# A change to a kernel

A Trainium2 kernel in raw Bass. Each change is traced through the code before it is run; then its result is given, and at the end why.

## The inputs

From the reference program:

~~~python
kernel_name = 'mk_early_fusion_d2_tok_img768_r4_f39c64'
~~~

The reference program's inputs, by name, type and shape:

~~~text
x: float32 [2, 3, 64, 64]
txt: float32 [2, 32, 192]
L0_tok_W0: float32 [64, 48]
L0_tok_b0: float32 [64]
L0_tok_W1: float32 [64, 192]
L0_tok_b1: float32 [64]
L0_tok_W2: float32 [64, 768]
L0_tok_b2: float32 [64]
L0_tok_Wf: float32 [192, 192]
L0_tok_bf: float32 [192]
L0_tok_idx0: int32 [4096]
L0_tok_idx1: int32 [1024]
L0_tok_idx2: int32 [256]
L0_attn_Wq: float32 [192, 192]
L0_attn_Wk: float32 [192, 192]
L0_attn_Wv: float32 [192, 192]
L0_attn_Wo: float32 [192, 192]
L0_ffn_Wg: float32 [3, 192]
L0_ffn_W1: float32 [3, 192, 768]
L0_ffn_b1: float32 [3, 768]
L0_ffn_W2: float32 [3, 768, 192]
L0_ffn_b2: float32 [3, 192]
L1_attn_W_qkv: float32 [192, 576]
L1_attn_b_qkv: float32 [576]
L1_attn_W_proj: float32 [192, 192]
L1_attn_b_proj: float32 [192]
L1_ffn_w1: float32 [192, 96]
L1_ffn_b1: float32 [96]
L1_ffn_w2: float32 [96, 8]
L1_ffn_b2: float32 [8]
L1_ffn_down_w: float32 [8, 192, 256]
L1_ffn_down_b: float32 [8, 256]
L1_ffn_up_w: float32 [8, 256, 192]
L1_ffn_gamma: float32 [192]
L1_ffn_beta: float32 [192]
~~~

## The kernel

This version passes the check below. Parts that the changes do not touch are left out, as marked.

~~~python
from contextlib import ExitStack
import concourse.bass as bass
from concourse import mybir
F32 = mybir.dt.float32
BF16 = mybir.dt.bfloat16
I32 = mybir.dt.int32
U32 = mybir.dt.uint32
ALU = mybir.AluOpType
ACT = mybir.ActivationFunctionType
AX = mybir.AxisListType
NB = 2
P = 128
IMG, TXT = 256, 32
T = IMG + TXT
TP = 3 * P
SIZES = (P, P, TXT)
D = 192
HF = D // 2
NH, HD = 12, 16
HPG = 4
NG = NH // HPG
VW = 32
F0 = 768
NF = F0 // P
E0 = 3
E1, D1 = 8, 256
G1 = 96
# ... lines 28 to 30 left out
CAUSAL = sum(KEYW)
TILES = 2 * NH + NG
SW = T + 2
# ... lines 34 to 120 left out
def experts1(b):
    out = norm(3, b) + [("gate1", b)]
    for e in range(0, E1, ZG):
# ... lines 124 to 208 left out
        elif name == "tile" and args[1] == PROBS and args[2] > 0:
            keys += [("pt", args[0], args[2] - 1)]
        elif name == "drain" and args[1] == GT:
            keys += [("pt", args[0], GT - 1)]
        elif name == "part":
            keys += [("s1", args[0], args[1] + k) for k in range(args[2])]
    return {key: (n % RING, n // RING) for n, key in enumerate(keys)}
def fusion_program(nc, a, out):
    USES = plan_banks()
    COUNTED = counted_by()
    ctx = ExitStack()
    with ctx:
        def sb(name, shape, dt=F32):
            return ctx.enter_context(nc.sbuf_tensor(name, shape, dt))
        sems = {}
        def sem(*name):
            if name not in sems:
                sems[name] = ctx.enter_context(nc.semaphore("_".join(map(str, name))))
            return sems[name]
        ident = sb("ident", [P, P])
        ones_row = sb("ones_row", [1, P])
        ones_col = sb("ones_col", [P, 1])
        mask = sb("mask", [P, CAUSAL])
        iota8 = sb("iota8", [P, E1])
        idx = sb("idx", [P, 42], I32)
# ... lines 234 to 241 stand in the diff
        b_v = sb("b_v", [P, D])
        b_o = sb("b_o", [P, D])
# ... lines 244 to 250 stand in the diff
        b_z = sb("b_z", [P, E1, 2])
        gamma = sb("gamma", [P, D])
        beta = sb("beta", [P, D])
        pool_sb = sb("score_store", [P, NB, TILES * SW])
        scores = pool_sb[:].rearrange("p b (t n) -> p b t n", t=TILES)
        used = [0, 0]
        def share(b, parts, *shape):
            n = 1
            for k in shape:
                n *= k
            at = used[b]
            used[b] += n
            assert used[b] <= TILES * SW
            letters = "abcd"[0:len(shape)]
            return pool_sb[0:parts, b, at:at + n].rearrange(
                f"p ({' '.join(letters)}) -> p {' '.join(letters)}", **dict(zip(letters, shape)))
        picks = sum(PICKS)
        rows = share(1, P, picks, 2 * P).bitcast(I32)
        near = share(1, P, picks, 2 * P)
        chosen = near
        low = share(1, P, 2 * GROUP).bitcast(I32)
        low_is = share(1, P, 2 * GROUP, LO)
        pixels = share(1, P, PIX, LO)
# ... lines 274 to 280 stand in the diff
        patch1 = share(0, P, 8, NB * 12)
        patch2 = share(0, P, 2, NB * 48)
        seq0 = share(0, P, 2, NB, 48)
        seq1 = share(0, P, NB, 96)
        seq2 = share(0, P, NB, 96)
        t0 = share(0, 48, 2, NB, P)
        t1 = share(0, 96, NB, 2, 64)
        t2 = share(0, 96, NB, 8, 16)
        o1 = share(0, 64, NB, 64)
        o2 = share(0, 16, NB, 64)
        y_a = share(0, P, 2, NB, P)
        y_b = share(0, 64, 2, NB, P)
        w_tok1 = share(0, 96, 2, 64)
        w_tok2 = share(0, 96, 8, 64)
        w_tok0 = share(0, 48, 64)
        b_f = share(0, P, D)
        wf_a = share(0, P, D)
        wf_b = share(0, 64, D)
        interp1 = share(0, 64, IMG)
# ... lines 300 to 306 stand in the diff
        moments = sb("moments", [P, NB, 3, 2])
        var = sb("var", [P, NB, 3])
        std = sb("std", [P, NB, 3])
# ... lines 310 to 316 stand in the diff
        own_rows = sb("own_rows", [P, HPG, TXT])
        vals = sb("vals", [P, NB, 3, NH, VW])
        y_sb = sb("y_sb", [P, 2, TP])
        den = sb("den", [P, 2, 3, HPG])
        rden = sb("rden", [P, 2, 3, HPG])
        att = sb("att", [P, NB, 3, D])
        attT = sb("attT", [HF, NB, 2, TP])
        lg0 = sb("lg0", [1, NB, 8])
        top0 = sb("top0", [1, NB, 8])
        arg0 = sb("arg0", [1, NB, 8], U32)
        neg0 = sb("neg0", [1, NB])
        exp0 = sb("exp0", [1, NB, E0])
        sum0 = sb("sum0", [1, NB])
        wt0 = sb("wt0", [1, NB])
        wcol0 = sb("wcol0", [P, NB])
        xmean = sb("xmean", [HF, NB, 2])
        smax = sb("smax", [P, NB, TILES])
        nbias = sb("nbias", [P, NB, TILES])
        thr = sb("thr", [P, NB, TILES])
        key_var = sb("key_var", [P, NG, HPG])
        squares = zT[:, 0:NG, 0, :]
        last_squares = zT[:, 0:NG, 1, 0:P]
        bracket = sb("bracket", [P, NB, 3, 2, TILES])
        side = sb("side", [P, 2, TILES])
        diff = sb("diff", [P, NB, 2, 2, TILES])
        factor = sb("factor", [P, 3])
# ... lines 343 to 353 left out
        ps = sb("ps", [P, PR, TP])
        sq = sb("sq", [P, SQR, CAUSAL])
        psT = sb("psT", [P, PTR, TP])
        gT = sb("gT", [G1, NB, TP])
        lg1 = sb("lg1", [P, NB, 3, E1])
        max1 = sb("max1", [P, NB, 3])
        e1 = sb("e1", [P, NB, 3, E1])
# ... lines 361 to 364 left out
        hit = sb("hit", [P, NB, 2, 3, E1])
        w1 = sb("w1", [P, NB, 3, E1])
# ... lines 367 to 374 left out
        def filled(eng, *key):
            k, n = USES[key]
            eng.wait_ge(bank_full[k], n + 1)
            return banks[:, k, :]
        def emptied(eng, *key):
            k, n = USES[key]
            eng.wait_ge(bank_free[k], n + 1)
        def free_of(*key):
            return bank_free[USES[key][0]]
        def parts_done(n):
            return n // GT * len(parts_of_group()) + part_of(n % GT) + 1
        def outputs_made(eng, n):
            b, e = divmod(n, E1)
            if b == 0:
                eng.wait_ge(sem("out1_ready"), 2 * (e + 1))
            else:
                filled(eng, "up1", b, e, 1)
        block = ctx.enter_context(nc.Block())
        row_parts = ((0, 2), (2, HALFWAY), (HALFWAY, picks))
        LOADS = [
            ("idx", [(idx, "idx")]),
            ("rows0", [(mid, "mid"), (rows[:, 0:2], a["rows"][:, 0:2])]),
            ("pixels", [(iota_lo[:, 0, :], "iota_lo"), (pixels, "pixels")]),
            ("rows1", [(rows[:, 2:HALFWAY], a["rows"][:, 2:HALFWAY])]),
            ("rows2", [(rows[:, HALFWAY:picks], a["rows"][:, HALFWAY:picks])]),
# ... lines 400 to 410 stand in the diff
        def loaded(eng, group):
            eng.wait_ge(sem("loaded", group), N_LOADS[group])
        @block.sync
        def _(sp):
            for group, items in LOADS:
                for dst, name in items:
                    sp.dma_start(dst[:], a[name] if isinstance(name, str) else name).then_inc(sem("loaded", group), 16)
                if group == "pixels":
                    sp.wait_ge(sem("resid_zero"), 1)
                    for b in range(NB):
                        sp.dma_start(resid[0:TXT, b, 2, :], a["txt"][b]).then_inc(sem("text_in"), 16)
            for b in range(NB):
                sp.wait_ge(sem("expert_known", b), 1)
                e = sp.value_load(arg0[0:1, b, 0:1], min_val=0, max_val=E0 - 1)
                one = bass.ds(e, 1)
# ... lines 426 to 432 stand in the diff
                if b:
                    filled(sp, "down0", b - 1, 1)
                sp.dma_start(w_dn0, a["w_dn0"][one, :, :, :].rearrange("e p c n -> (e p) c n")).then_inc(sem("down_in", b), 16)
# ... lines 436 to 442 stand in the diff
                sp.dma_start(out[b, 0:IMG, :].rearrange("(c p) d -> p c d", p=P), fin[:, b, 0:2, :]).then_inc(sem("stored"), 16)
                sp.dma_start(out[b, IMG:T, :], fin[0:TXT, b, 2, :]).then_inc(sem("stored"), 16)
            sp.wait_ge(sem("stored"), 64)
        @block.gpsimd
        def _(pool):
            pool.memset(resid[:, :, 2, :], 0.0).then_inc(sem("resid_zero"), 1)
            pool.memset(ident[:], 0.0).then_inc(sem("ident"), 1)
            pool.wait_ge(sem("ident"), 1)
            pool.affine_select(out=ident[:], in_=ident[:], compare_op=ALU.not_equal, fill=1.0, base=0,
                               pattern=[[-1, P]], channel_multiplier=1).then_inc(sem("ident"), 1)
            loaded(pool, "idx")
            def gather(dst, src, col, done):
                pool.indirect_dma_start(out=dst, out_offset=None, in_=src,
                                        in_offset=bass.IndirectOffsetOnAxis(ap=idx[:, col:col + 1], axis=0)).then_inc(done, 16)
            for k in range(8):
                gather(patch1[:, k, :], a["x1"], 32 + k, sem("patch1_in"))
            for k in range(2):
                gather(patch2[:, k, :], a["x2"], 40 + k, sem("patch2_in"))
            for gh in range(2):
                for s in range(2 * PICKS[gh], GROUP):
                    gather(patch0[:, gh, s, :], a["x0"], 16 * gh + s, sem("patch0_in", gh))
            pool_steps = [0]
            def step(ins):
                pool_steps[0] += 1
                ins.then_inc(sem("pool_step"), 1)
# ... lines 468 to 475 left out
            def first_guess(i):
# ... lines 477 to 479 left out
                mean = scores[:, b, cs, T]
# ... lines 481 to 514 left out
            def spread_last(b):
                loaded(pool, "att1")
# ... lines 517 to 541 left out
            def sub(i, t):
# ... lines 543 to 545 left out
                pool.tensor_tensor(w, scores[:, i // NG, (i % NG) * GT + t, 0:T], w, ALU.subtract).then_inc(sem("pool_subs"), 1)
            def add_to_residual(row, i, b):
                pool.wait_ge(sem("xhat_ready", i, b), 3)
                r = resid[:, b, :, :]
                pool.tensor_tensor(r, r, row[:].unsqueeze(1).to_broadcast([P, 3, D]), ALU.add).then_inc(sem("resid_plus", i, b), 1)
            for name, *args in ORDER:
# ... lines 552 to 558 left out
                elif name == "gate1":
                    b, = args
                    loaded(pool, "ffn1")
# ... lines 562 to 567 left out
                    deviations(*args)
                elif name == "leave":
                    i, k = args
                    if k == 0:
                        first_guess(i)
                    elif k in ACT_COUNTS:
                        draw_in(i, k - 1)
                elif name == "finish":
                    deviation(4, *args)
        @block.scalar
        def _(act):
            def out_of(ins, *key):
                ins.then_inc(free_of(*key), 1)
            def image():
                act.wait_ge(sem("ones_set"), 1)
                for n, (start, stop) in enumerate(row_parts):
                    loaded(act, f"rows{n}")
                    act.activation(near[:, start:stop], rows[:, start:stop], ACT.Square, bias=mid[:]).then_inc(sem("near_ready"), 1)
                p = filled(act, "o2")
                out_of(act.activation(o2.rearrange("p b n -> p (b n)"), p[0:16, 0:NB * 64], ACT.Copy), "o2")
                for gh in range(2):
                    pt = filled(act, "t0", gh)
                    out_of(act.activation(t0[:, gh, :, :].rearrange("p b n -> p (b n)"), pt[0:48, 0:NB * P], ACT.Copy), "t0", gh)
                    for b in range(NB):
                        py = filled(act, "y", gh, b)
                        act.activation(y_a[:, gh, b, :], py[:, 0:P], ACT.Identity, bias=b_tok01[:, 0:1]).then_inc(sem("y_a_ready"), 1)
# ... lines 594 to 600 stand in the diff
                p = filled(act, "qk", i, b, j)
                if i == 0:
                    ins = act.activation(keys[:, b, j - NG, 0:T], p[:, 0:T], ACT.Copy)
                else:
                    act.wait_ge(sem("b_q_ready"), 1)
                    ins = act.activation(queries[:, b, j, :], p[:, 0:T], ACT.Identity, scale=0.25 * TINY, bias=b_q[:, j:j + 1])
                out_of(ins, "qk", i, b, j)
            def square(b, h):
                n = b * NH + h
                p = filled(act, "s0", b, h)
                if n >= SQR:
                    act.wait_ge(sem("sq_used"), (n - SQR) // HPG + 1)
                out_of(act.activation(sq[:, n % SQR, :], p[:, 0:CAUSAL], ACT.Square, scale=0.25, bias=ones_col[:, 0:1]), "s0", b, h)
            def expert_weight(b):
                act.wait_ge(sem("expert_known", b), 1)
                act.activation(exp0[:, b, :], lg0[:, b, 0:E0], ACT.Exp, bias=neg0[:, b:b + 1],
                               accum_out=sum0[:, b:b + 1]).then_inc(sem("sum0_ready", b), 1)
            def hidden0(b, f):
                if f == 0:
                    act.wait_ge(sem("up_bias_in", b), 16)
                    if b:
                        filled(act, "down0", b - 1, 1)
                p = filled(act, "up0", b, f)
                out_of(act.activation(hid0[:, f, :], p[:, 0:T], ACT.Gelu, bias=b_up0[:, b, f:f + 1]), "up0", b, f)
            def exp_tile(i, t):
# ... lines 626 to 629 left out
                act.activation(es[:, n % PR, :], scores[:, b, at, 0:T], ACT.Exp, scale=1.0 / TINY,
                               bias=nbias[:, b, at:at + 1]).then_inc(sem("es_ready"), 1)
            def turn_tile(i, t):
# ... lines 633 to 636 left out
                out_of(act.activation(psT[:, n % PTR, :], p[:, 0:TP], ACT.Copy), "pt", i, t)
            def y_copy(i, b, g):
# ... lines 639 to 645 left out
                act.activation(y_sb[:, i, 0:T], y_bank[i], ACT.Copy).then_inc(sem("y_copied", i), 1)
            signs_made = [0]
            def sign_tile(i, t):
# ... lines 649 to 651 left out
                act.activation(signs[:, n % 2, :], scores[:, b, at, 0:T], ACT.Sign, scale=-1.0, bias=bracket[:, b, 0, 0, at:at + 1],
                               accum_out=bracket[:, b, 0, 1, at:at + 1]).then_inc(sem("act_counted"), 1)
                signs_made[0] += 1
            def gate1(b):
                p = filled(act, "gate1", b)
                out_of(act.activation(gT[:, b, 0:T], p[0:G1, 0:T], ACT.Gelu, bias=b_g1[:, 0:1]), "gate1", b)
# ... lines 658 to 660 left out
            def hidden1(b, e):
                n = b * E1 + e
                for c in range(2):
# ... lines 664 to 666 left out
                    out_of(act.activation(zT[:, n % ZG, c, :], p[:, 0:T], ACT.Gelu, bias=b_z[:, e, c:c + 1]), "z", b, e, c)
            for name, *args in ORDER:
                if name == "image":
                    image()
                elif name == "turn":
                    half_out(xT, "turn", *args)
# ... lines 673 to 711 left out
        def _(pe):
# ... lines 713 to 728 left out
            def image():
# ... lines 730 to 742 left out
                loaded(pe, "tok")
# ... lines 744 to 765 left out
                pe.wait_ge(sem("seq0_ready"), gh + 1)
                p = bank("t0", gh)
                for b in range(NB):
                    mm = pe.transpose(p[0:48, b * P:(b + 1) * P], seq0[:, gh, b, :], ident[:])
                full(mm, "t0", gh)
            def levels(gh):
                half = slice(gh * P, gh * P + P)
                emptied(pe, "t0", gh)
                for b in range(NB):
                    p = bank("y", gh, b)
                    pe.matmul(p[0:64, 0:P], w_tok0[:], t0[:, gh, b, :], start=True, stop=True)
                    pe.matmul(p[64:128, 0:P], o1[:, b, :], interp1[:, half], start=True, stop=True)
                    full(pe.matmul(p[0:64, P:2 * P], o2[:, b, :], interp2[:, half], start=True, stop=True), "y", gh, b)
            def fuse(gh):
                for b in range(NB):
                    p = bank("h", gh, b)
                    emptied(pe, "y", gh, b)
                    pe.matmul(p[:, 0:D], y_a[:, gh, b, :], wf_a[:], start=True, stop=False)
                    full(pe.matmul(p[:, 0:D], y_b[:, gh, b, :], wf_b[:], start=False, stop=True), "h", gh, b)
            def turn(src, name, i, b):
                for kc in range(2):
                    p = bank(name, i, b, kc)
                    for c in range(3):
                        mm = pe.transpose(p[0:HF, c * P:(c + 1) * P], src[:, b, c, kc * HF:(kc + 1) * HF], ident[:])
                    full(mm, name, i, b, kc)
            def turned(i, b):
# ... lines 792 to 797 stand in the diff
                        n = SIZES[c]
                        mm = pe.matmul(p[0:HF, kc:kc + 1], xhat[0:n, b, c, kc * HF:(kc + 1) * HF], ones_col[0:n, :],
                                       start=(c == 0), stop=(c == 2))
                full(mm, "token_sum", i, b)
            def qk_step(i, b, j):
                loaded(pe, f"att{i}")
                turned(2 * i, b)
                p = bank("qk", i, b, j)
                for kc in range(2):
                    mm = pe.matmul(p[:, 0:T], w_qk[i][:, kc, j, :], xT[:, b, kc, 0:T], start=(kc == 0), stop=(kc == 1))
                full(mm, "qk", i, b, j)
            def tokens_by(name, i, b, srcT, weights):
                for part in range(2):
                    p = bank(name, i, b, part)
                    for c in ((0, 1), (2,))[part]:
                        m = SIZES[c]
                        at = D * (c % 2)
                        for kc in range(2):
# ... lines 816 to 821 stand in the diff
                tokens_by("proj", i, b, attT, w_o)
            def scores0(b, g):
                if g == 0:
                    pe.wait_ge(sem("pads_set"), 1)
                    for j in range(2 * NG):
                        emptied(pe, "qk", 0, b, j)
                heads = [(hh, bank("s0", b, g * HPG + hh)) for hh in range(HPG)]
                for c in range(3):
                    for hh, p in heads:
                        r = 32 * hh
                        mm = pe.matmul(p[:, KEYAT[c]:KEYAT[c] + KEYW[c]], keys[r:r + 32, b, g, c * P:(c + 1) * P],
                                       queries[r:r + 32, b, g, c * P:T], start=True, stop=True, tile_position=(r, 0))
                        if c == 2:
                            full(mm, "s0", b, g * HPG + hh)
            def values0(b, g):
                if g == 0:
                    for part in range(2):
                        emptied(pe, "v", 0, b, part)
                n = (b * NG + g) * HPG
                if n:
                    pe.wait_ge(sem("y_copied", 0), n // HPG)
                pe.wait_ge(sem("pm_ready"), n + HPG)
                for kc in range(3):
                    for hh in range(HPG):
                        r = VW * hh
                        mm = pe.matmul(y_bank[0][r:r + VW, kc * P:T], vals[:, b, kc, g * HPG + hh, :],
# ... lines 848 to 856 left out
            def route0(b):
                loaded(pe, "ffn0")
# ... lines 859 to 867 left out
            def up0(b, f):
                if f == 0:
                    turned(1, b)
# ... lines 871 to 873 left out
                for kc in range(2):
                    mm = pe.matmul(p[:, 0:T], w_up0[:, kc, f * P:(f + 1) * P], xT[:, b, kc, 0:T], start=(kc == 0), stop=(kc == 1))
# ... lines 876 to 953 left out
            def gate1(b):
                loaded(pe, "ffn1")
                turned(3, b)
                p = bank("gate1", b)
                for kc in range(2):
                    mm = pe.matmul(p[0:G1, 0:T], w_g1[:, kc, :], xT[:, b, kc, 0:T], start=(kc == 0), stop=(kc == 1))
                full(mm, "gate1", b)
            def logits1(b):
                p = bank("logits1", b)
                emptied(pe, "gate1", b)
                for c in range(3):
                    pe.matmul(p[:, c * E1:(c + 1) * E1], gT[:, b, c * P:(c + 1) * P], w_l1[:], start=True, stop=False)
                    mm = pe.matmul(p[:, c * E1:(c + 1) * E1], ones_row[:], b_l1[:], start=False, stop=True)
                full(mm, "logits1", b)
            def z_step(b, e):
                pe.wait_ge(sem("experts_in", e), 32)
                for f in range(2):
                    p = bank("z", b, e, f)
                    for kc in range(2):
                        mm = pe.matmul(p[:, 0:T], w_z[:, e, kc, f * P:(f + 1) * P], xT[:, b, kc, 0:T], start=(kc == 0), stop=(kc == 1))
                    full(mm, "z", b, e, f)
            def up1(b, e):
                n = b * E1 + e
                for f in range(2):
                    emptied(pe, "z", b, e, f)
                if b == 0:
                    pe.wait_ge(*((sem("out1_added"), 2 * e) if e else (sem("down_added"), 2)))
                for part in range(2):
                    p = bank("up1", b, e, part) if b else token_out[part]
                    for c in ((0, 1), (2,))[part]:
                        m = SIZES[c]
                        at = D * (c % 2)
                        for f in range(2):
                            mm = pe.matmul(p[0:m, at:at + D], zT[:, n % ZG, f, c * P:c * P + m], w_u[:, e, f, :],
                                           start=(f == 0), stop=(f == 1))
                    if b:
                        full(mm, "up1", b, e, part)
                    else:
                        mm.then_inc(sem("out1_ready"), 1)
            for name, *args in ORDER:
                if name == "image":
                    image()
                elif name == "turn":
                    pe.wait_ge(sem("xhat_ready", *args), 3)
                    turn(xhat, "turn", *args)
                elif name == "token_sum":
                    token_sum(*args)
# ... lines 1001 to 1007 stand in the diff
                    values0(*args)
                elif name == "y_norm":
                    turn_group(*args)
                elif name == "turn_att":
                    for g in range(NG):
                        emptied(pe, "y_norm", *args, g)
                    turn(att, "turn_att", *args)
                elif name == "proj":
                    proj(*args)
                elif name == "route0":
                    route0(*args)
                elif name == "gate0":
                    gate0(*args)
                elif name == "up0":
                    up0(*args)
                elif name == "down0":
                    down0(*args)
                elif name == "spread1":
                    spread1(*args)
                elif name == "part":
                    scores1(*args)
                elif name == "tile":
                    i, k, t = args
                    if k == PROBS:
                        if t >= 1:
# ... lines 1033 to 1040 left out
                    for first, count in parts_of_group():
                        if t - LAG == first + count - 1:
                            values1(i, first, count)
                elif name == "found":
                    sum_hits(*args)
                elif name == "gate1":
                    gate1(*args)
                elif name == "logits1":
                    logits1(*args)
                elif name == "z":
                    z_step(*args)
                elif name == "up1":
                    up1(*args)
        @block.vector
        def _(dve):
            steps = [0]
            def step(ins):
                steps[0] += 1
                ins.then_inc(sem("dve_step"), 1)
            def settle():
                dve.wait_ge(sem("dve_step"), steps[0])
            def out_of(ins, *key):
                ins.then_inc(free_of(*key), 1)
            dve.memset(ones_row[:], 1.0)
            dve.memset(ones_col[:], 1.0).then_inc(sem("ones_set"), 1)
            dve.memset(vals[:], 1.0).then_inc(sem("vals_set"), 1)
# ... lines 1067 to 1072 stand in the diff
                dve.tensor_copy(dst.rearrange("p b (k f) -> p k b f", f=f), src.rearrange("p k (b f) -> p k b f", b=NB)).then_inc(done, 1)
            def sum_pixels(gh, start, stop):
                for j in range(start, stop + 1):
                    if j < stop:
                        p = filled(dve, "pair", gh, j)
                        if j < start + 3:
                            settle()
                        else:
                            dve.wait_ge(sem("dve_step"), steps[0] - 1)
                        out_of(dve.tensor_tensor(picked[:, j % 3], p[:, 0:2 * PIX * LO].rearrange("p (k f l) -> p k f l", k=2, f=PIX),
                                                 low_is[:, gh * GROUP + 2 * j:gh * GROUP + 2 * j + 2].unsqueeze(2).to_broadcast([P, 2, PIX, LO]),
                                                 ALU.mult), "pair", gh, j)
                    if j > start:
                        emptied(dve, "pair", gh, j - 1)
                        step(dve.tensor_reduce(patch0[:, gh, 2 * j - 2:2 * j, :], picked[:, (j - 1) % 3], AX.X, ALU.add))
            def image():
                loaded(dve, "pixels")
                loaded(dve, "idx")
                step(dve.tensor_scalar(low, idx[:, 0:2 * GROUP], LO - 1, None, ALU.bitwise_and))
                settle()
                step(dve.tensor_tensor(low_is, low.unsqueeze(2).to_broadcast([P, 2 * GROUP, LO]),
                                       iota_lo.to_broadcast([P, 2 * GROUP, LO]), ALU.is_equal))
                choose(0)
                choose(1)
                sum_pixels(0, 0, EARLY)
                choose(2)
                dve.wait_ge(sem("patch1_in"), 128)
# ... lines 1100 to 1103 left out
                out_of(dve.tensor_copy(t1.rearrange("p b k n -> p (b k n)"), p[0:96, 0:NB * P]), "t1")
                p = filled(dve, "t2")
                out_of(dve.tensor_copy(t2.rearrange("p b k n -> p (b k n)"), p[0:96, 0:NB * P]), "t2")
# ... lines 1107 to 1109 left out
                out_of(dve.tensor_copy(o1.rearrange("p b n -> p (b n)"), p[0:64, 0:NB * 64]), "o1")
# ... lines 1111 to 1114 left out
            def tokens_out(gh, b):
                p = filled(dve, "h", gh, b)
                out_of(dve.tensor_tensor(resid[:, b, gh, :], p[:, 0:D], b_f[:], ALU.add), "h", gh, b)
# ... lines 1118 to 1129 left out
                    dve.bn_aggr(moments[:, b, c, :], stats[:, b, c, :]).then_inc(sem("moments_ready", i, b), 1)
            def stats_step(i, b):
                if i == 0:
                    dve.wait_ge(sem("text_in"), 32)
                    emptied(dve, "h", 0, b)
                    for c in (2, 0):
                        step(dve.bn_stats(stats[:, b, c, :], resid[:, b, c, :]))
                    tokens_out(1, b)
                    emptied(dve, "h", 1, b)
                    step(dve.bn_stats(stats[:, b, 1, :], resid[:, b, 1, :]))
                else:
                    if i == 2 and b:
                        dve.wait_ge(sem("down_added"), 2)
                    else:
                        for part in range(2):
                            emptied(dve, *(("proj", 0, b), ("down0", b), ("proj", 1, b))[i - 1], part)
                    for c in range(3):
                        step(dve.bn_stats(stats[:, b, c, :], resid[:, b, c, :]))
                moments_of(i, b)
            def normed(i, b, src, dst):
                dve.wait_ge(sem("std_ready", i, b), 1)
                step(dve.reciprocal(rstd[:, b, :], std[:, b, :]))
                settle()
                for c in range(3):
                    dve.tensor_scalar(dst[:, b, c, :], src[:, b, c, :], moments[:, b, c, 0:1], rstd[:, b, c:c + 1],
# ... lines 1155 to 1161 stand in the diff
            def qk_out(i, b, j):
                if j // NG != i:
                    return
                p = filled(dve, "qk", i, b, j)
                if i == 0:
                    out_of(dve.tensor_copy(queries[:, b, j, :], p[:, 0:T]), "qk", i, b, j)
                    return
                g = j - NG
                out_of(dve.tensor_scalar(keys[:, b, g, 0:T], p[:, 0:T], b_qk[:, j:j + 1], None, ALU.add), "qk", i, b, j)
                emptied(dve, "qk", i, b, j)
                step(dve.bn_stats(stats[:, b, g, :], keys[:, b, g, 0:T]))
                settle()
                dve.bn_aggr(keys[:, b, g, T:T + 2], stats[:, b, g, :]).then_inc(sem("key_stats", b), 1)
            def spread1(b):
                p = filled(dve, "spread1", b)
                out_of(dve.tensor_copy(spread[:, b, :], p[:, 0:TILES]), "spread1", b)
            def weigh(b, h):
                n = b * NH + h
                emptied(dve, "s0", b, h)
                w = sq[:, n % SQR, :]
                dve.scalar_tensor_tensor(w, w, 1.0, mask[:], ALU.add, ALU.mult).then_inc(sem("pm_ready"), 1)
            def values(i, b):
                p = filled(dve, "v", i, b, 0)
                v = vals[:, b, 0:2, :, 0:HD]
                y = p[:, 0:2 * D].rearrange("p (c h w) -> p c h w", c=2, h=NH)
                bias = b_v[:].rearrange("p (h w) -> p h w", h=NH)
                if i == 0:
                    out_of(dve.tensor_copy(v, y), "v", i, b, 0)
                else:
                    dve.tensor_tensor(v[:, 0], y[:, 0], bias, ALU.add)
                    out_of(dve.tensor_tensor(v[:, 1], y[:, 1], bias, ALU.add), "v", i, b, 0)
# ... lines 1193 to 1195 left out
                if i == 0:
                    out_of(dve.tensor_copy(v, y), "v", i, b, 1)
                else:
                    out_of(dve.tensor_tensor(v, y, bias[0:TXT], ALU.add), "v", i, b, 1)
            def normalize(i, b, g):
                p = filled(dve, "y_norm", i, b, g)
                y = p[:, 0:TP].rearrange("p (c h w) -> p c h w", c=3, h=HPG)
# ... lines 1203 to 1206 left out
                ins = dve.tensor_tensor(att[:, b, :, g * HPG * HD:(g + 1) * HPG * HD].rearrange("p c (h w) -> p c h w", h=HPG),
                                        y[:, :, :, 0:HD], rden[:, i, :, :].unsqueeze(3).to_broadcast([P, 3, HPG, HD]), ALU.mult)
                out_of(ins, "y_norm", i, b, g)
            def add_projection(i, b):
# ... lines 1211 to 1214 left out
                out_of(dve.tensor_tensor(r, p[:, 0:2 * D], r, ALU.add), "proj", i, b, 0)
                p = filled(dve, "proj", i, b, 1)
                r = resid[0:TXT, b, 2, :]
                out_of(dve.tensor_tensor(r, p[0:TXT, 0:D], r, ALU.add), "proj", i, b, 1)
            def route0(b):
                p = filled(dve, "route0", b)
                out_of(dve.tensor_copy(lg0[:, b, 0:E0], p[0:1, 0:E0]), "route0", b)
# ... lines 1222 to 1227 left out
            def gate0(b):
# ... lines 1229 to 1231 left out
                out_of(dve.tensor_copy(wcol0[:, b:b + 1], p[:, 0:1]), "gate0", b)
            def add_expert0(b):
                emptied(dve, "gate0", b)
                for part in range(2):
# ... lines 1236 to 1243 left out
                    ins = dve.scalar_tensor_tensor(r, p[0:m, 0:D * (2 - part)], wcol0[0:m, b:b + 1], r, ALU.mult, ALU.add)
                    if b:
                        ins.then_inc(sem("down_added"), 1)
                    else:
                        out_of(ins, "down0", b, part)
            def pick_exactly(b, g):
                rounds = (TOPK + 7) // 8
                with dve.Fori(0, GT) as t:
                    dve.sem_clear(sem("pick_step"))
                    dve.tensor_copy(work[:, 0, :], scores[:, b, g * GT:(g + 1) * GT, 0:T][:, bass.ds(t, 1), :].rearrange("p a n -> p (a n)")).then_inc(sem("pick_step"), 1)
# ... lines 1254 to 1265 left out
            def tile_row(i, t):
                return scores[:, i // NG, (i % NG) * GT + t, 0:T]
            def row_max(i, t):
                b, at = divmod(i * GT + t, TILES)
                p = filled(dve, "s1", i, t)
                out_of(dve.tensor_scalar(scores[:, b, at, 0:T + 1], p[:, 0:T + 1], 1.0, None, ALU.mult, ALU.max,
# ... lines 1272 to 1316 left out
            def copy_hits(i):
                p = filled(dve, "found", i)
                out_of(dve.tensor_copy(all_hits[:], p[0:1, 0:1]), "found", i)
# ... lines 1320 to 1339 left out
            def logits1(b):
                p = filled(dve, "logits1", b)
                pl = p[:, 0:3 * E1].rearrange("p (c e) -> p c e", c=3)
                step(dve.tensor_reduce(max1[:, b, :], pl, AX.X, ALU.max))
                settle()
                out_of(dve.tensor_tensor(lg1[:, b, :, :], pl, max1[:, b, :].unsqueeze(2).to_broadcast([P, 3, E1]), ALU.subtract), "logits1", b)
# ... lines 1346 to 1354 left out
                for k in range(2):
                    step(dve.tensor_tensor(hit[:, b, k, :, :], iota8[:].unsqueeze(1).to_broadcast([P, 3, E1]),
                                           arg1f[:, b, :, k:k + 1].to_broadcast([P, 3, E1]), ALU.is_equal))
# ... lines 1358 to 1360 left out
            def weights1(b):
# ... lines 1362 to 1371 left out
                step(dve.tensor_tensor(w1[:, b, :, :], w1[:, b, :, :], s1[:, b, :].unsqueeze(2).to_broadcast([P, 3, E1]), ALU.mult))
                settle()
            def add_expert1(b, e):
# ... lines 1375 to 1380 left out
                for part in range(2):
# ... lines 1382 to 1389 left out
                    if b:
                        out_of(ins, "up1", b, e, part)
# ... lines 1392 to 1399 left out
            def finish(b):
                sums_there(b, E1 - 1)
# ... lines 1402 to 1404 left out
                dve.wait_ge(sem("moments_ready", 4, b), 3)
                for c in range(3):
                    step(dve.scalar_tensor_tensor(fin[:, b, c, :], acc[:, b, c, :], moments[:, b, c, 0:1], gamma[:], ALU.subtract, ALU.mult))
                dve.wait_ge(sem("std_ready", 4, b), 1)
                step(dve.reciprocal(rstd[:, b, :], std[:, b, :]))
                settle()
                dve.wait_ge(sem("resid_plus", 3, b), 1)
                for c in range(3):
                    dve.scalar_tensor_tensor(fin[:, b, c, :], fin[:, b, c, :], rstd[:, b, c:c + 1], resid[:, b, c, :],
                                             ALU.mult, ALU.add).then_inc(sem("fin_ready", b), 1)
            for name, *args in ORDER:
                if name == "image":
                    image()
                    dve.wait_ge(sem("vals_set"), 1)
                    dve.wait_ge(sem("lg0_set"), 1)
                    loaded(dve, "att0")
                    loaded(dve, "att1")
                    dve.tensor_scalar(b_q[:], b_qk[:, 0:NG], 0.25 * TINY, None, ALU.mult).then_inc(sem("b_q_ready"), 1)
                    step(dve.tensor_scalar(count_of[:, 0:8], iota8[:], -1.0, NEAR - 1.0, ALU.mult, ALU.add))
                    step(dve.memset(count_of[:, 8:9], float(NEAR)))
                elif name == "stats":
                    stats_step(*args)
                elif name == "norm":
                    normed(*args, resid, xhat)
                elif name == "turn":
                    half_out(xT, "turn", *args)
                elif name == "token_sum":
                    means(*args)
                elif name == "qk":
                    qk_out(*args)
                elif name == "v":
                    values(*args)
                elif name == "weigh0":
                    b, g = args
                    for hh in range(HPG):
                        weigh(b, g * HPG + hh)
                elif name == "y_norm":
                    normalize(*args)
                elif name == "turn_att":
                    half_out(attT, "turn_att", *args)
                elif name == "proj":
                    add_projection(*args)
                elif name == "route0":
                    route0(*args)
                elif name == "gate0":
                    gate0(*args)
                elif name == "add0":
                    add_expert0(*args)
                elif name == "enter":
                    i, k = args
                    if 2 <= k <= MARK:
                        next_guess(i, k - 1)
                    if 1 <= k <= MARK:
                        dve.wait_ge(sem("guess_ready", i), k)
                    if k == PROBS:
                        check(i)
# ... lines 1461 to 1487 left out
                elif name == "route1":
                    if args[0] == 0:
                        loaded(dve, "ffn1")
# ... lines 1491 to 1496 left out
def kernel(x, txt, L0_tok_W0, L0_tok_b0, L0_tok_W1, L0_tok_b1, L0_tok_W2, L0_tok_b2, L0_tok_Wf, L0_tok_bf,
# ... lines 1498 to 1507 left out
    def halves(w):
        return w.reshape(2, HF, -1).transpose(1, 0, 2)
# ... lines 1510 to 1522 left out
    def qk_weights(wq, wk):
        return np.concatenate([halves(heads(wq)), halves(heads(wk))], axis=2).reshape(HF, 2, 2 * NG, P)
    tri = (np.arange(T)[None, :] >= np.arange(P)[:, None]).astype(np.float32)
    qkv_w, qkv_b = L1_attn_W_qkv, L1_attn_b_qkv
    arrays = {
# ... lines 1528 to 1542 left out
        "mask": np.concatenate([tri[:, 0:w] for w in KEYW], axis=1),
        "own_rows": np.repeat(np.kron(np.eye(HPG, dtype=np.float32), np.ones((32, 1), np.float32))[:, :, None], TXT, axis=2),
        "iota8": np.tile(np.arange(E1, dtype=np.float32), (P, 1)),
        "w_qk0": qk_weights(L0_attn_Wq.T, L0_attn_Wk.T), "w_v0": halves(L0_attn_Wv.T), "w_o0": halves(L0_attn_Wo.T),
        "w_qk1": qk_weights(qkv_w[:, 0:D], qkv_w[:, D:2 * D]), "w_v1": halves(qkv_w[:, 2 * D:]),
        "w_o1": halves(L1_attn_W_proj),
        "b_qk": np.concatenate([heads(qkv_b[0:D]), heads(qkv_b[D:2 * D])]).reshape(2 * NG, P).T,
        "b_v": np.broadcast_to(qkv_b[2 * D:], (P, D)), "b_o": np.broadcast_to(L1_attn_b_proj, (P, D)),
        "w_g0": halves(L0_ffn_Wg.T),
        "w_up0": L0_ffn_W1.reshape(E0, 2, HF, F0).transpose(0, 2, 1, 3),
        "b_up0": L0_ffn_b1.reshape(E0, NF, P).transpose(0, 2, 1),
        "w_dn0": L0_ffn_W2.reshape(E0, NF, P, D).transpose(0, 2, 1, 3), "b_dn0": L0_ffn_b2,
        "w_g1": halves(L1_ffn_w1), "b_g1": L1_ffn_b1[:, None], "w_l1": L1_ffn_w2, "b_l1": L1_ffn_b2[None, :],
        "w_z": L1_ffn_down_w.reshape(E1, 2, HF, D1).transpose(2, 0, 1, 3),
        "b_z": L1_ffn_down_b.reshape(E1, 2, P).transpose(2, 0, 1),
        "w_u": L1_ffn_up_w.reshape(E1, 2, P, D).transpose(2, 0, 1, 3),
# ... lines 1559 to 1567 left out
~~~

## The check

Each version is built for the chip and then run in the instruction-level simulator with its race detector on. The run must end, and the outputs must be finite and agree with the reference within bounds. A version can fail by a data race, a semaphore race, a deadlock, NaN or inf, wrong values, a read of memory that it has not written, or a refusal by the build. The simulator fills memory that was never written with NaN and refuses most reads of bytes that still belong to an earlier tile.

## Change 1, to the kernel above

~~~diff
--- before.py
+++ after.py
@@ -234,8 +234,8 @@
         mid = sb("mid", [P, 1])
         b_tok01 = sb("b_tok01", [P, 1])
         b_tok2 = sb("b_tok2", [64, 1])
-        w_qk = [sb(f"w_qk{i}", [HF, 2, 2 * NG, P]) for i in range(2)]
-        w_v = [sb(f"w_v{i}", [HF, 2, D]) for i in range(2)]
+        w_qk = [sb(f"w_qk{i}", [P, 2, 2 * NG, P]) for i in range(2)]
+        w_v = [sb(f"w_v{i}", [P, 2, D]) for i in range(2)]
         w_o = [sb(f"w_o{i}", [HF, 2, D]) for i in range(2)]
         b_qk = sb("b_qk", [P, 2 * NG])
         b_q = sb("b_q", [P, NG])
@@ -244,7 +244,7 @@
         w_g0 = sb("w_g0", [HF, 2, E0])
         b_up0 = sb("b_up0", [P, NB, NF])
         b_dn0 = sb("b_dn0", [1, NB, D])
-        w_g1 = sb("w_g1", [HF, 2, G1])
+        w_g1 = sb("w_g1", [P, 2, G1])
         b_g1 = sb("b_g1", [G1, 1])
         w_l1 = sb("w_l1", [G1, E1])
         b_l1 = sb("b_l1", [1, E1])
@@ -274,7 +274,7 @@
         iota_lo = share(1, P, 1, LO)
         picked = share(1, P, 3, 2 * PIX * LO).rearrange("p k (a f l) -> p k a f l", a=2, f=PIX)
         used[1] = 0
-        w_up0 = share(1, HF, 2, F0)
+        w_up0 = share(1, P, 2, F0)
         hid0 = share(1, P, NF, T)
         w_dn0 = share(1, P, NF, D)
         patch0 = share(0, P, 2, 16, NB * 3)
@@ -300,7 +300,7 @@
         interp2 = share(0, 16, IMG)
         zT = sb("zT", [P, ZG, 2, T])
         used[0] = 0
-        w_z = share(0, HF, E1, 2, D1)
+        w_z = share(0, P, E1, 2, D1)
         w_u = share(0, P, E1, 2, D)
         resid = sb("resid", [P, NB, 3, D])
         stats = sb("stats", [P, NB, 3, 6])
@@ -310,7 +310,7 @@
         half = sb("half", [P, 3])
         rstd = sb("rstd", [P, NB, 3])
         xhat = sb("xhat", [P, NB, 3, D])
-        xT = sb("xT", [HF, NB, 2, TP])
+        xT = sb("xT", [P, NB, 2, TP])
         queries = sb("queries", [P, NB, NG, T])
         keys = sb("keys", [P, NB, NG, TP])
         last_queries = sb("last_queries", [P, NB, NG, HPG, TXT])
@@ -400,11 +400,11 @@
             ("tok", [(w_tok1, "w_tok1"), (w_tok2, "w_tok2"), (w_tok0, "w_tok0"), (interp1, "interp1"),
                      (interp2, "interp2"), (b_tok01, "b_tok01"), (b_tok2, "b_tok2"), (wf_a, "wf_a"),
                      (wf_b, "wf_b"), (b_f, "b_f")]),
-            ("att0", [(w_qk[0], "w_qk0"), (w_v[0], "w_v0"), (w_o[0], "w_o0"), (mask, "mask")]),
+            ("att0", [(w_qk[0][0:HF], "w_qk0"), (w_v[0][0:HF], "w_v0"), (w_o[0], "w_o0"), (mask, "mask")]),
             ("ffn0", [(w_g0, "w_g0")]),
-            ("att1", [(w_qk[1], "w_qk1"), (w_v[1], "w_v1"), (w_o[1], "w_o1"), (b_qk, "b_qk"),
+            ("att1", [(w_qk[1][0:HF], "w_qk1"), (w_v[1][0:HF], "w_v1"), (w_o[1], "w_o1"), (b_qk, "b_qk"),
                       (b_v, "b_v"), (b_o, "b_o"), (iota8, "iota8"), (own_rows, "own_rows")]),
-            ("ffn1", [(w_g1, "w_g1"), (b_g1, "b_g1"), (w_l1, "w_l1"), (b_l1, "b_l1"), (b_z, "b_z"),
+            ("ffn1", [(w_g1[0:HF], "w_g1"), (b_g1, "b_g1"), (w_l1, "w_l1"), (b_l1, "b_l1"), (b_z, "b_z"),
                       (gamma, "gamma"), (beta, "beta")]),
         ]
         N_LOADS = {k: 16 * len(v) for k, v in LOADS}
@@ -426,7 +426,7 @@
                 if b:
                     filled(sp, "up0", b - 1, NF - 1)
                 for n in range(2):
-                    sp.dma_start(w_up0[:, :, n * F0 // 2:(n + 1) * F0 // 2],
+                    sp.dma_start(w_up0[0:HF, :, n * F0 // 2:(n + 1) * F0 // 2],
                                  a["w_up0"][one, :, :, n * F0 // 2:(n + 1) * F0 // 2].rearrange("e p c n -> (e p) c n")).then_inc(sem("up_half_in", b, n), 16)
                     if n == 0:
                         sp.dma_start(b_up0[:, b, :], a["b_up0"][one, :, :].rearrange("e p n -> (e p) n")).then_inc(sem("up_bias_in", b), 16)
@@ -436,7 +436,7 @@
                 sp.dma_start(b_dn0[:, b, :], a["b_dn0"][one, :]).then_inc(sem("down_in", b), 16)
             sp.wait_ge(sem("ps_ready"), TILES)
             for e in range(E1):
-                sp.dma_start(w_z[:, e], a["w_z"][:, e]).then_inc(sem("experts_in", e), 16)
+                sp.dma_start(w_z[0:HF, e], a["w_z"][:, e]).then_inc(sem("experts_in", e), 16)
                 sp.dma_start(w_u[:, e], a["w_u"][:, e]).then_inc(sem("experts_in", e), 16)
             for b in range(NB):
                 sp.wait_ge(sem("fin_ready", b), 3)
@@ -594,7 +594,7 @@
                         out_of(act.activation(y_b[:, gh, b, :], py[0:64, P:2 * P], ACT.Identity, bias=b_tok2[:, 0:1]), "y", gh, b)
             def half_out(dst, name, i, b):
                 p = filled(act, name, i, b, 0)
-                out_of(act.activation(dst[:, b, 0, :], p[0:HF, 0:TP], ACT.Copy), name, i, b, 0)
+                out_of(act.activation(dst[0:HF, b, 0, :], p[0:HF, 0:TP], ACT.Copy), name, i, b, 0)
             def qk_out(i, b, j):
                 if j // NG == i:
                     return
@@ -792,6 +792,7 @@
                 for part in range(2):
                     emptied(pe, "turn", i, b, part)
             def token_sum(i, b):
+                pe.wait_ge(sem("xhat_ready", i, b), 3)
                 p = bank("token_sum", i, b)
                 for kc in range(2):
                     for c in range(3):
@@ -816,6 +817,10 @@
                             mm = pe.matmul(p[0:m, at:at + D], srcT[:, b, kc, c * P:c * P + m], weights[i][:, kc, :],
                                            start=(kc == 0), stop=(kc == 1))
                     full(mm, name, i, b, part)
+            def values_in(i, b):
+                loaded(pe, f"att{i}")
+                turned(2 * i, b)
+                tokens_by("v", i, b, xT, w_v)
             def proj(i, b):
                 for kc in range(2):
                     emptied(pe, "turn_att", i, b, kc)
@@ -1001,7 +1006,7 @@
                 elif name == "qk":
                     qk_step(*args)
                 elif name == "v":
-                    tokens_by("v", *args, xT, w_v)
+                    values_in(*args)
                 elif name == "scores0":
                     scores0(*args)
                 elif name == "values0":
@@ -1067,6 +1072,12 @@
             dve.memset(y_sb[:, :, T:TP], 1.0)
             dve.memset(ps[:, :, T:TP], 0.0)
             dve.memset(gT[:, :, T:TP], 0.0)
+            dve.memset(xT[HF:P], 0.0)
+            for i in range(2):
+                dve.memset(w_qk[i][HF:P], 0.0)
+                dve.memset(w_v[i][HF:P], 0.0)
+            dve.memset(w_g1[HF:P], 0.0)
+            dve.memset(scores[HF:P, 0, :, T + 1:SW], 0.0)
             dve.memset(keys[:, :, :, T:TP], 0.0).then_inc(sem("pads_set"), 1)
             dve.memset(lg0[:], -3e38).then_inc(sem("lg0_set"), 1)
             def by_sequence(dst, src, f, done):
@@ -1155,7 +1166,7 @@
                                       ALU.subtract, ALU.mult).then_inc(sem("xhat_ready", i, b), 1)
             def half_out(dst, name, i, b):
                 p = filled(dve, name, i, b, 1)
-                out_of(dve.tensor_copy(dst[:, b, 1, :], p[0:HF, 0:TP]), name, i, b, 1)
+                out_of(dve.tensor_copy(dst[0:HF, b, 1, :], p[0:HF, 0:TP]), name, i, b, 1)
             def means(i, b):
                 p = filled(dve, "token_sum", i, b)
                 out_of(dve.tensor_scalar(xmean[:, b, :], p[0:HF, 0:2], 1.0 / T, None, ALU.mult), "token_sum", i, b)
~~~

### Trace

1. The hunks in order.
   - `w_qk`, `w_v`: 96 to 128 partitions.
   - `w_g1`: the same.
   - `w_up0`: the `share(1, ...)` view grows to 128 partitions, offsets unchanged.
   - `w_z`: the `share(0, ...)` view grows to 128 partitions, offsets unchanged.
   - `xT`: 96 to 128 partitions.
   - `LOADS`: w_qk, w_v and w_g1 are loaded into `[0:HF]`.
   - SP loads of `w_up0` and `w_z` now name `[0:HF]`.
   - Both `half_out` functions write `dst[0:HF, ...]`, for xT and attT.
   - `token_sum` gains `pe.wait_ge(sem("xhat_ready", i, b), 3)`.
   - `values_in` adds a load wait and `turned` before `tokens_by`.
   - DVE gains memsets over partitions 96 to 127 of xT, w_qk, w_v and w_g1, and over column T+1 of every tile of `scores[.., 0, ..]`.

2. Shapes. `qk_step` multiplies `w_qk[i][:, kc, j, :]` by `xT[:, b, kc, 0:T]`, so K is now 128 on both operands. The `up0`, `gate1`, `z_step` and `values_in` operands also have 128 partitions on both sides. `attT` stays at 96 with `w_o` at 96; `dst[0:HF]` on attT is its full height. The route consumer uses `xmean`, still 96. Per-partition space does not grow, because height costs no bytes along a partition. Nothing is refused here.

3. Are rows 96 to 127 finite where they are multiplied? xT there is zeroed by `dve.memset(xT[HF:P], 0.0)`, and both half_outs stay under row 96. w_qk, w_v and w_g1 rows are zeroed too, in bytes disjoint from their DMAs at `[0:HF]`. PE reads them after `xhat_ready`, `turn` and the DVE copy of half 1; the first and the last of these come from DVE instructions much later than the memsets. The in-order Vector queue, with its many settled steps, carries this.

4. `w_up0` rows 96 to 127 are not cleared. The view is floats 0 to 1535 of batch 1 of the store. What lies there? `rows = share(1, P, picks, 2 * P)` starts at 0 and is loaded on all 128 partitions; after it comes `near`, written by ACT on all partitions. With 256 floats per pick, six picks fill 1536 from `rows`, and a smaller picks leaves the remainder to `near`. The rows are loaded as int32; small integers read as fp32 are tiny finite numbers, and times a zero in xT they give 0. The actual picks value and the row array are left out, but nothing printed gives NaN.

5. `w_z` rows 96 to 127 lie in batch 0 of the store, floats 0 to 4095. At that point they hold scores. SW = 290, and `row_max` writes `scores[:, b, at, 0:T + 1]`, columns 0 to 288. Column 289 of each tile is written by no printed score writer, which is why the new memset covers `T + 1:SW`. So the intent is clear: 0 times finite is 0. The question is what else uses those bytes at the time of the memset.

6. The memset touches floats 290k + 289 for k = 0 to 26, partitions 96 to 127, batch 0: 289, 579, 869, ..., 4349, ..., 7829. It is issued near the start of the Vector block, before `pads_set`. The early image buffers share that space:
   - patch0: 2\*16\*6 = 192, floats 0 to 191.
   - patch1: 8\*24 = 192, floats 192 to 383.
   - patch2: 96, floats 384 to 479.
   - seq0: 480 to 671; seq1: 672 to 863; seq2: 864 to 1055.
   - t0: 1056 to 1567; t1: to 1823; t2: to 2079; o1: to 2207; o2: to 2335.
   - y_a: 2336 to 2847; y_b: to 3359; w_tok1: to 3487; w_tok2: to 3999; w_tok0: to 4063.
   - b_f: 4064 to 4255; wf_a: 4256 to 4447.

7. Take k = 0. Float 289 is in patch1: 289 − 192 = 97, hence k index 4, column 1. `patch1` spans all P partitions, so rows 96 to 127 are included. Its writer is `gather(patch1[:, k, :], a["x1"], 32 + k, sem("patch1_in"))`, an indirect DMA from GpSimd. What does Pool wait for first? `pool.wait_ge(sem("ident"), 1)`, incremented by Pool itself, and `loaded(pool, "idx")`, incremented by an SP DMA. The lines between the start of the Pool block and the gathers are all printed, and none waits on a DVE semaphore. In the other direction, DVE waits for nothing before the memset: the printed DVE lines from `ones_row` to `pads_set` carry no wait. The two writes therefore cover the same bytes without any order.

8. Could another path order them? The DVE wait `dve.wait_ge(sem("patch1_in"), 128)` comes after the memset, so it orders only the later read. `idx` loads from SP depend on nothing. No path exists either way.

9. Take k = 14: 14\*290 + 289 = 4349, inside wf_a at column 93. `wf_a` is loaded by SP in group "tok". SP's only wait before it is `sp.wait_ge(sem("resid_zero"), 1)`, set by Pool's first memset. That gives no order with DVE either, so this is a second conflict. If the memset lost its race in time, a zero would sit in weights.

10. Among the other columns: 579 is in seq0, filled later by DVE's own `by_sequence`; 2609 is in y_a, written by ACT after PE banks that depend on DVE. Floats in tensors below 96 rows (w_tok1, o1, t1) are not touched at partitions 96 and up. These give nothing more.

11. The added waits. `xhat_ready` reaches 3 per (i, b) from three `tensor_scalar` increments, and the turn already waits for 3, so `token_sum` cannot stall on it. `values_in` waits on `att{i}`, which SP sends unconditionally, and on `turned(2*i, b)`, the same events as `qk_step`. No cycle appears.

12. Weighing. Numbers would probably come right, since the memset is early and the DMAs are slow. The race, however, is present on every schedule: DVE's memset of `scores[HF:P, 0, :, T + 1:SW]` against the GpSimd gather into `patch1` and SP's load of `wf_a`. The detector should report it at the start, ahead of any doubt about stale rows under `w_up0`. The forecast is a data race.

Verdict before the run: it fails with a data race (chance of passing: 5 in 100).

### Result

The version failed with a data race.

~~~text
RaceCondition: Single-core race (core 0)
WRITE(score_store) without proper synchronization with prior op WRITE(score_store) which is DVE instruction #13, but this WRITE is only synchronized with DVE instructions through #0. The current op is SDMA packets on SWDGE queue 0 (qPoolDynamic) engines 0,1,2,3,4,5,6,7,8,9,10,11,12,13,14,15 (#4 on engine 0).
Prior Instruction I-3476 : DVE Memset out=[dt.float32@score_store_set+1503649:[[15660, 32], [290, 27]]] mode=Const constant=0 
Current Instruction I-203 :  PL DMACopy out=[dt.float32@score_store_set+288:[[15660, 128], [1, 24]]] in=[dt.float32@in_x1_set:[[24, 1024], [1, 24]], dt.int32@idx_set+36:[[42, 128], [1, 1]], R[Pool_last_index_201]] queue=qPoolDynamic mode=Copy oob_is_err=True cce_op=AluOpType.bypass single_packet=False ant_dge_precooked=False  update:S[patch1_in]+=16
~~~

## Trying a fix

Steps 6 to 8 found it. DVE memset #13 (I-3476) is `scores[HF:P, 0, :, T + 1:SW]`, step 290, count 27, on 32 partitions. The GpSimd gather I-203 writes offset 288, 24 wide, on 128 partitions: `patch1[:, 4, :]`, which holds 289. Step 9 adds `wf_a`.

~~~diff
--- before.py
+++ after.py
@@ -1078,5 +1078,4 @@
                 dve.memset(w_v[i][HF:P], 0.0)
             dve.memset(w_g1[HF:P], 0.0)
-            dve.memset(scores[HF:P, 0, :, T + 1:SW], 0.0)
             dve.memset(keys[:, :, :, T:TP], 0.0).then_inc(sem("pads_set"), 1)
             dve.memset(lg0[:], -3e38).then_inc(sem("lg0_set"), 1)
@@ -1148,4 +1147,6 @@
                     tokens_out(1, b)
                     emptied(dve, "h", 1, b)
+                    if b == NB - 1:
+                        dve.memset(scores[HF:P, 0, :, T + 1:SW], 0.0)
                     step(dve.bn_stats(stats[:, b, 1, :], resid[:, b, 1, :]))
                 else:
~~~

The clear now follows the last `h` bank, so the gathers, the `wf_a` load and PE's reads of `seq0`, `y_a` and `wf_a` are ordered before it. Later `xhat_ready` increments carry it to PE before `z_step`. No count changes. The remaining risks are left-out users of column T + 1 and the old contents of rows 96 to 127 under `w_up0` and `w_z`, which the race hid; they look finite. Chance of passing: 81 in 100.

The patched version passed the check.

The run bears out the move past the image stage: the race is gone and no second fault shows. The patched version was not run on a chip. It is a cure, with the clear kept. The cause's "Step 9 adds `wf_a`" is false: offset 4349 lies in `b_f`, whose load and read are ordered before the clear too. The columns from k = 14 on lie past `w_z`.

## Why change 1 failed

Two writes of one byte by different engines, or by an engine and a DMA, need a wait or an explicit drain, or a chain of these, that orders them; the message reports that none does here. Before the change no early clear touched the store, and `w_z` had 96 partitions, so PE read nothing below them.

A chip could be harmed: the engines run independently, and a zero landing after the gather corrupts a patch. At one cycle per element, the memsets of `vals`, `xT`, `w_qk`, `w_v` and `w_g1` alone take about 8 µs first (7872 elements), against about 2 µs fixed for a DMA. No run printed here shows a corrupted result.

The trace in hindsight. The forecast was right, and step 7 decided it with the reported pair.

Step 6 is false: "patch2: 96, floats 384 to 479". It has 2·96 = 192 floats, 384 to 575, so each later range starts 96 too low.

Step 9 is therefore false: "4349, inside wf_a at column 93". `b_f` holds 4160 to 4351, so 4349 is its column 189, and `wf_a` (4352 to 4543) is untouched. Step 12 repeats `wf_a`. SP's unordered load of `b_f` is still a likely second race in the failing version; the patched version clears after it.

Step 12's "the memset is early" is unsupported as a claim about time: at least 7872 elements of memsets precede it. The message names the memset as the prior write, so it came first in this simulated run, but nothing fixes that order.

Step 4 rested on the unseen value of picks. The patched version's run shows no failure from those stale rows, in the simulator.

To carry over. When a change adds a write through one view of shared storage, compute its partitions and flat offsets against every other view of that storage, and look for what orders it, such as a wait, an explicit drain or a chain of waits, with each other read or write of those bytes, by the same engine too.
